# A change to a kernel

A Trainium2 kernel in Tile for eight cores. Each change is traced through the code before it is run; then its result is given, and at the end why.

## The inputs

From the reference program:

~~~python
kernel_name = 'mk_sandwich_d1_jaxref_r8_614a85'
_drawn_inputs = setup_float32
def setup_float32(seed: int=0):
    np.random.seed(seed)
    _w = jnp.asarray
    def _L0_attn_setup():
        import jax, jax.numpy as jnp
        import numpy as np
        DIM = 128
        key = jax.random.key(0)
        kx, kw = jax.random.split(key)
        x = jax.random.normal(kx, (4, 256, DIM), dtype=jnp.float32)
        W_qkv = jax.random.normal(kw, (3 * DIM, DIM), dtype=jnp.float32) * DIM ** (-0.5)
        return {'x': x, 'W_qkv': W_qkv}
    _L0_attn_in = _L0_attn_setup()
    def _L0_ffn_setup():
        import jax, jax.numpy as jnp
        import numpy as np
        D_IN, D_HID = (128, 512)
        def _ternary(key, shape):
            return jax.random.randint(key, shape, -1, 2).astype(jnp.float32)
        def _tlin(x, w, s):
            return jnp.einsum('bsi,oi->bso', x, w) * s
        key = jax.random.key(0)
        ks = jax.random.split(key, 12)
        inv = lambda fan: 1.0 / np.sqrt(fan).astype(np.float32)
        return {'x': jax.random.normal(ks[0], (4, 256, D_IN), dtype=jnp.float32), 'w1_w': _ternary(ks[1], (D_HID, D_IN)), 'w1_s': jax.random.uniform(ks[2], (D_HID,), dtype=jnp.float32) * inv(D_IN), 'w2_w': _ternary(ks[3], (D_HID, D_IN)), 'w2_s': jax.random.uniform(ks[4], (D_HID,), dtype=jnp.float32) * inv(D_IN), 'h1_w': _ternary(ks[5], (D_HID, D_HID)), 'h1_s': jax.random.uniform(ks[6], (D_HID,), dtype=jnp.float32) * inv(D_HID), 'h2_w': _ternary(ks[7], (D_HID, D_HID)), 'h2_s': jax.random.uniform(ks[8], (D_HID,), dtype=jnp.float32) * inv(D_HID), 'w3_w': _ternary(ks[9], (D_IN, D_HID)), 'w3_s': jax.random.uniform(ks[10], (D_IN,), dtype=jnp.float32) * inv(D_HID)}
    _L0_ffn_in = _L0_ffn_setup()
    _d = {'L0_attn_x': _L0_attn_in['x'], 'L0_attn_W_qkv': _L0_attn_in['W_qkv'], 'L0_ffn_w1_w': _L0_ffn_in['w1_w'], 'L0_ffn_w1_s': _L0_ffn_in['w1_s'], 'L0_ffn_w2_w': _L0_ffn_in['w2_w'], 'L0_ffn_w2_s': _L0_ffn_in['w2_s'], 'L0_ffn_h1_w': _L0_ffn_in['h1_w'], 'L0_ffn_h1_s': _L0_ffn_in['h1_s'], 'L0_ffn_h2_w': _L0_ffn_in['h2_w'], 'L0_ffn_h2_s': _L0_ffn_in['h2_s'], 'L0_ffn_w3_w': _L0_ffn_in['w3_w'], 'L0_ffn_w3_s': _L0_ffn_in['w3_s']}
    _x0 = _d['L0_attn_x']
    _d['L0_attn_x'] = jax.random.normal(jax.random.fold_in(jax.random.key(0), 1), (8, 256, 128), dtype=_x0.dtype)
    del _x0
    return _d
def setup_float32(seed=0):
    import zlib
    import numpy as np
    out = dict(_drawn_inputs(seed))
    spreads = {}
    factors = {}
    for name, (base, spread) in spreads.items():
        noise = np.random.default_rng([zlib.crc32(name.encode()), seed]).standard_normal(out[name].shape)
        drawn = base * np.exp(spread * noise) if base else spread * noise
        out[name] = jnp.asarray(drawn.astype(out[name].dtype))
    for name, factor in factors.items():
        out[name] = (out[name] * factor).astype(out[name].dtype)
    return out
def setup_inputs():
    return {k: jnp.asarray(v).astype(jnp.bfloat16) for k, v in setup_float32(0).items()}
~~~

## The kernel

This version passes the check below.

~~~python
import math
from concourse import bass, mybir
from concourse.kernels.custom_comms.operand import get_peer_info
from concourse.libnrt import PhysicalAddress
F32 = mybir.dt.float32
BF16 = mybir.dt.bfloat16
I32 = mybir.dt.int32
ALU = mybir.AluOpType
ACT = mybir.ActivationFunctionType
AX = mybir.AxisListType
ENG = mybir.EngineType
EPS = 1e-5
GROUPS = [list(range(8))]
def input_shard_spec():
    return {"L0_attn_x": (("core_a", "core_b", "hbm"), None, None)}
def kernel(tc, ins, outs):
    nc = tc.nc
    with (
        tc.sbuf_pool(name="const", bufs=1) as cp,
        tc.sbuf_pool(name="wk", bufs=2) as wk,
        tc.psum_pool(name="ps", bufs=1) as ps,
    ):
        every = cp.tile([128, 8, 256], BF16, name="every")
        with tc.manual_schedule():
            fin, ffn = attention(tc, nc, ins, cp, wk, ps)
            with tc.collective(replica_groups=GROUPS, shared_outs=[every[:]], sems=2) as cc:
                ffn()
                gather(tc, nc, cc, every, fin, outs[0])
def eps_columns():
    left = 128 * EPS
    cols = []
    for i in range(3):
        step = 2.0 ** (math.floor(math.log2(left ** 0.5)) - 7)
        e = step * math.floor(left ** 0.5 / step)
        cols.append(e)
        left -= e * e
    return cols
def root_of(arm):
    for pnc in range(8):
        pa = PhysicalAddress(arm.pa.node_id, arm.pa.rid, pnc)
        if pa.to_logical() == arm.logical - arm.logical % 8:
            return pa
    raise ValueError(arm)
def gather(tc, nc, cc, every, fin, out):
    for arm in tc.SwitchCoreId([ENG.Pool, ENG.SP], n=128):
        rank = arm.logical % 8
        root = root_of(arm)
        to = get_peer_info(arm.pa, root)
        if rank:
            for t in range(2):
                cc.remote_dma(every[:, rank, 128 * t:128 * t + 128], fin[:, t], remote_sem=cc.sems[rank // 4],
                              pid=to.peer_pid, routing_id=to.peer_routing_id, dma_engine_mask=to.peer_dma_mask)
            continue
        cc.wait_entry_barrier(synchronizes=[])
        nc.sync.dma_start(out=out[0].rearrange("(p t) d -> p t d", t=2), in_=fin[:])
        arrivals = [0, 0]
        for pnc in range(8):
            pa = PhysicalAddress(arm.pa.node_id, arm.pa.rid, pnc)
            if pa.to_logical() % 8:
                arrivals[pa.to_logical() % 8 // 4] += 2 * get_peer_info(pa, root).peer_dma_mask.bit_count()
        for g, rows in enumerate((slice(1, 4), slice(4, 8))):
            cc.wait_inc(cc.sems[g], arrivals[g], acquire=[every[:, rows]])
            nc.sync.dma_start(out=out[rows].rearrange("r (p t) d -> p r (t d)", t=2), in_=every[:, rows])
def attention(tc, nc, ins, cp, wk, ps):
    V = nc.vector
    A = nc.scalar
    T = nc.tensor
    G = nc.gpsimd
    S = nc.sync
    wqkv = ins["L0_attn_W_qkv"]
    def bank(i, shape, name, dtype=F32):
        return ps.tile(shape, dtype, name=name, tag=f"bank{i}")
    xt = cp.tile([128, 2, 128], BF16, name="xt")
    S.dma_start(out=xt[:], in_=ins["L0_attn_x"][0].rearrange("(p t) d -> p t d", t=2))
    wq = cp.tile([128, 3, 128], BF16, name="wq")
    A.dma_start(out=wq[:], in_=wqkv[:, :].rearrange("(j e) d -> e j d", j=3))
    w3 = cp.tile([128, 512], BF16, name="w3")
    A.preload_act_table_set("natural_log_exp_and_others")
    A.dma_start(out=w3[:], in_=ins["L0_ffn_w3_w"][:, :])
    wT = {n: cp.tile([128, 1 if n[0] == "w" else 4, 512], BF16, name=n + "T") for n in ("h1", "w1", "w2", "h2")}
    for n in wT:
        S.dma_start_transpose(out=wT[n][:], in_=ins[f"L0_ffn_{n}_w"][:, :])
    ones = cp.tile([128, 512], BF16, name="ones")
    V.memset(ones[:, 0:128], 1.0)
    V.memset(ones[:, 128:512], 1.0)
    epst = cp.tile([128, 1], F32, name="epst")
    V.memset(epst[:], EPS)
    vaug = cp.tile([128, 2, 132], BF16, name="vaug")
    for i, e in enumerate(eps_columns()):
        V.memset(vaug[:, :, 128 + i:129 + i], e)
    V.memset(vaug[:, :, 131:132], 1.0)
    ident = cp.tile([128, 128], BF16, name="ident")
    G.affine_select(out=ident[:], in_=ones[:, 0:128], compare_op=ALU.is_equal, fill=0.0, base=0,
                    pattern=[[-1, 128]], channel_multiplier=1)
    cen = cp.tile([128, 128], BF16, name="cen")
    V.tensor_scalar(cen[:], ident[:], -1.0 / 128, None, ALU.add)
    s3 = cp.tile([128, 1], BF16, name="s3")
    sb = {n: cp.tile([128, 512], BF16, name=n + "s") for n in wT}
    for n in wT:
        G.dma_start(out=sb[n][:], in_=ins[f"L0_ffn_{n}_s"][:].rearrange("(o c) -> o c", o=1).broadcast_to([128, 512]))
    G.dma_start(out=s3[:], in_=ins["L0_ffn_w3_s"][:].rearrange("(p c) -> p c", c=1))
    ws = {n: cp.tile(list(wT[n].shape), BF16, name=n + "w") for n in wT}
    def scale(eng, n, k):
        eng.tensor_tensor(ws[n][:, k], wT[n][:, k], sb[n][:], ALU.mult)
    wb = bank(7, [128, 512], "wb")
    def heat(n, cols=512):
        for _ in range(n):
            T.matmul(wb[:, 0:cols], ones[:, 0:128], ones[:, 0:cols], start=True, stop=True)
    mv1 = cp.tile([128, 2, 2], F32, name="mv1")
    l1 = wk.tile([128, 2], F32, name="l1")
    r1 = wk.tile([128, 2], F32, name="r1")
    st1 = [wk.tile([128, 6], F32, name="st1") for _ in range(2)]
    V.bn_stats(out=st1[0][:], in_=xt[:, 0])
    V.bn_stats(out=st1[1][:], in_=xt[:, 1])
    for t in range(2):
        V.bn_aggr(out=mv1[:, t], in_=st1[t][:])
    for t in range(2):
        A.activation(l1[:, t:t + 1], mv1[:, t, 1:2], ACT.Ln, bias=epst[:])
    for t in range(2):
        A.activation(r1[:, t:t + 1], l1[:, t:t + 1], ACT.Exp, scale=-0.5)
    negm = wk.tile([128, 2], F32, name="negm")
    V.tensor_scalar(negm[:], mv1[:, :, 0], -1.0, None, ALU.mult)
    v1e = wk.tile([128, 2], F32, name="v1e")
    V.tensor_scalar(v1e[:], mv1[:, :, 1], 1.0 + EPS, None, ALU.add)
    heat(5)
    m_ps = bank(0, [128, 128], "m_ps")
    T.matmul(m_ps[:], wq[:, 0], wq[:, 1], start=True, stop=True)
    wv_ps = bank(6, [128, 128], "wv_ps")
    T.matmul(wv_ps[:], wq[:, 2], cen[:], start=True, stop=True)
    msb = cp.tile([128, 128], BF16, name="msb")
    A.mul(msb[:], m_ps[:], 128.0 ** -0.5)
    heat(1, 512)
    heat(2, 128)
    xh = wk.tile([128, 2, 128], BF16, name="xh")
    xhT = cp.tile([128, 2, 128], BF16, name="xhT")
    tT = cp.tile([128, 2, 128], BF16, name="tT")
    for t in range(2):
        V.tensor_scalar(xh[:, t], xt[:, t], mv1[:, t, 0:1], r1[:, t:t + 1], ALU.subtract, ALU.mult)
    for t in range(2):
        xhT_ps = bank(2 + t, [128, 128], f"xhT_ps{t}", BF16)
        T.transpose(xhT_ps[:], xh[:, t], ident[:])
        (V.tensor_copy if t else A.copy)(xhT[:, t], xhT_ps[:])
    for t in range(2):
        t_ps = bank(4 + t, [128, 128], f"t_ps{t}")
        T.matmul(t_ps[:], msb[:], xhT[:, t], start=True, stop=True)
        (V.tensor_copy if t else A.copy)(tT[:, t], t_ps[:])
    heat(1, 320)
    wvT = cp.tile([128, 128], BF16, name="wvT")
    A.copy(wvT[:], wv_ps[:])
    xc = cp.tile([128, 2, 128], F32, name="xc")
    for t in range(2):
        A.activation(xc[:, t], xt[:, t], ACT.Identity, bias=negm[:, t:t + 1])
    s_ps = []
    st_ps = []
    for h in range(2):
        s_ps.append(bank(h, [128, 2, 128], f"s_ps{h}"))
        T.matmul(s_ps[h][:], tT[:, h], xhT[:], start=True, stop=True)
    v_ps = bank(6, [128, 2, 128], "v_ps")
    for t in range(2):
        T.matmul(v_ps[:, t], xhT[:, t], wvT[:], start=True, stop=True)
    for h in range(2):
        st_ps.append(bank(2 + h, [128, 2, 128], f"st_ps{h}"))
        for m in range(2):
            T.matmul(st_ps[h][:, m], xhT[:, m], tT[:, h], start=(m == 0), stop=False)
    A.copy(vaug[:, :, 0:128], v_ps[:])
    d3 = cp.tile([128, 128], BF16, name="d3")
    w3T = cp.tile([128, 4, 128], BF16, name="w3T")
    scale(G, "h1", 1)
    scale(G, "h1", 2)
    scale(G, "w1", 0)
    scale(G, "h1", 3)
    G.tensor_scalar(d3[:], cen[:], s3[:], 1.0, ALU.mult, ALU.mult)
    mx = [wk.tile([128, 1], F32, name="mx") for _ in range(2)]
    dg = [wk.tile([128, 128], BF16, name="dg") for _ in range(2)]
    for h in range(2):
        V.reduce_max(out=mx[h][:], in_=s_ps[h][:].rearrange("p a b -> p (a b)"), axis=AX.X)
    for h in range(2):
        V.tensor_scalar(dg[h][:], ident[:], mx[h][:], -1.0, ALU.mult, ALU.mult)
    scale(V, "h1", 0)
    scale(V, "w2", 0)
    pT = []
    for h in range(2):
        for m in range(2):
            T.matmul(st_ps[h][:, m], ones[:, 0:128], dg[h][:], start=False, stop=(m == 1))
        pT.append(wk.tile([128, 2, 128], BF16, name="pT"))
        A.activation(pT[h][:], st_ps[h][:], ACT.Exp)
    u = []
    ua = []
    for h in range(2):
        ua.append(bank((6, 2)[h], [128, 131], f"ua{h}"))
        u.append(bank(h, [128, 132], f"u{h}"))
        for m in range(2):
            T.matmul(ua[h][:], pT[h][:, m], vaug[:, m, 0:131], start=(m == 0), stop=(m == 1))
        for m in range(2):
            T.matmul(u[h][:], pT[h][:, m], vaug[:, m], start=(m == 0), stop=(m == 1))
    mu = wk.tile([128, 2], F32, name="mu")
    l2 = wk.tile([128, 2], F32, name="l2")
    r2 = wk.tile([128, 2], F32, name="r2")
    i2 = wk.tile([128, 2], F32, name="i2")
    q2 = wk.tile([128, 2], F32, name="q2")
    cr = wk.tile([128, 2], F32, name="cr")
    b3 = wk.tile([128, 2], F32, name="b3")
    l3 = wk.tile([128, 2], F32, name="l3")
    r3 = wk.tile([128, 2], F32, name="r3")
    hs = [slice(h, h + 1) for h in range(2)]
    for h in range(2):
        sq = wk.tile([128, 131], BF16, name="sq")
        A.activation(sq[:], ua[h][:], ACT.Square, scale=128.0 ** -0.5, accum_out=mu[:, hs[h]])
    for h in range(2):
        A.activation(l2[:, hs[h]], mu[:, hs[h]], ACT.Ln)
    for h in range(2):
        A.activation(r2[:, hs[h]], l2[:, hs[h]], ACT.Exp, scale=-0.5)
    for h in range(2):
        V.tensor_scalar(q2[:, hs[h]], u[h][:, 131:132], u[h][:, 131:132], -EPS, ALU.mult, ALU.mult)
        if h:
            V.reciprocal(out=i2[:], in_=mu[:])
        uc = wk.tile([128, 128], F32, name="uc")
        V.scalar_tensor_tensor(uc[:], u[h][:, 0:128], 2.0 / 128, xc[:, h], ALU.mult, ALU.mult, accum_out=cr[:, hs[h]])
    for h in range(2):
        V.scalar_tensor_tensor(b3[:, hs[h]], q2[:, hs[h]], i2[:, hs[h]], v1e[:, hs[h]], ALU.mult, ALU.add)
    for h in range(2):
        A.activation(l3[:, hs[h]], cr[:, hs[h]], ACT.Ln, scale=r2[:, hs[h]], bias=b3[:, hs[h]])
    for h in range(2):
        A.activation(r3[:, hs[h]], l3[:, hs[h]], ACT.Exp, scale=-0.5)
    A.preload_act_table_set("silu_and_others")
    x2c = cp.tile([128, 2, 128], BF16, name="x2c")
    for h in range(2):
        V.scalar_tensor_tensor(x2c[:, h], u[h][:, 0:128], r2[:, hs[h]], xc[:, h], ALU.mult, ALU.add)
    nT = cp.tile([128, 2, 128], BF16, name="nT")
    n = []
    heat(16, 128)
    n_ps = [bank(3, [128, 128], "n_ps0", BF16), bank(7, [128, 128], "n_ps1", BF16)]
    for t in range(2):
        xn = wk.tile([128, 128], BF16, name="xn")
        V.tensor_scalar(xn[:], x2c[:, t], r3[:, t:t + 1], None, ALU.mult)
        T.transpose(n_ps[t][:], xn[:], ident[:])
    for t in range(2):
        V.tensor_copy(nT[:, t], n_ps[t][:])
    fin = cp.tile([128, 2, 128], BF16, name="fin")
    def ffn():
        for k in range(2):
            scale(G, "h2", k)
        a1 = []
        a2 = []
        for h in range(2):
            a1.append(bank((5, 6)[h], [128, 4, 128], f"a1_{h}"))
            a2.append(bank((2, 3)[h], [128, 4, 128], f"a2_{h}"))
            for c in range(4):
                T.matmul(a1[h][:, c], ws["w1"][:, 0, 128 * c:128 * c + 128], nT[:, h], start=True, stop=True)
            for c in range(4):
                T.matmul(a2[h][:, c], ws["w2"][:, 0, 128 * c:128 * c + 128], nT[:, h], start=True, stop=True)
        x2 = cp.tile([128, 2, 128], F32, name="x2")
        for h in range(2):
            V.scalar_tensor_tensor(x2[:, h], u[h][:, 0:128], r2[:, hs[h]], xt[:, h], ALU.mult, ALU.add)
        act = []
        for h in range(2):
            hh = wk.tile([128, 4, 128], BF16, name="hh")
            sg = wk.tile([128, 4, 128], BF16, name="sg")
            for cs in ((slice(0, 1), slice(1, 2), slice(2, 4)) if h == 0 else (slice(0, 2), slice(2, 4))):
                A.activation(sg[:, cs], a1[h][:, cs], ACT.Silu)
                V.tensor_tensor(hh[:, cs], a2[h][:, cs], sg[:, cs], ALU.mult)
            act.append(hh)
        for k in range(2, 4):
            scale(V, "h2", k)
        A.preload_act_table_set("gelu_and_others")
        def hidden(w, rhs, name, banks, k_outer, middle=None):
            where = {}
            for i, lo, hi in banks:
                t = bank(i, [128, hi - lo, 128], f"{name}{lo}")
                for c in range(lo, hi):
                    where[c] = (t, c - lo, c == lo, c == hi - 1)
            order = [(k, c) for k in range(4) for c in range(4)] if k_outer else [(k, c) for c in range(4) for k in range(4)]
            for i, (k, c) in enumerate(order):
                if i == 12 and middle:
                    middle()
                t, j, first, last = where[c]
                T.matmul(t[:, j], w[:, k, 128 * c:128 * c + 128], rhs[:, k], start=(k == 0 and (first or not k_outer)),
                         stop=(k == 3 and (last or not k_outer)))
            return [(where[lo][0][:], lo, hi) for _, lo, hi in banks]
        def gelu(pieces, name):
            g = wk.tile([128, 4, 128], BF16, name=name)
            for piece, lo, hi in pieces:
                A.activation(g[:, lo:hi], piece, ACT.Gelu)
            return g
        def outp(g, y):
            for k in range(4):
                T.matmul(y[:], g[:, k], w3T[:, k], start=(k == 0), stop=(k == 3))
        g1 = []
        g2 = []
        p = hidden(ws["h1"], act[0], "b1_0", ((0, 0, 2), (1, 2, 4)), True)
        g1.append(gelu(p, "g1_0"))
        p = hidden(ws["h1"], act[1], "b1_1", ((4, 0, 2), (7, 2, 4)), True)
        g1.append(gelu(p, "g1_1"))
        p3 = bank(5, [128, 4, 128], "p3")
        for k in range(4):
            T.matmul(p3[:, k], w3[:, 128 * k:128 * k + 128], d3[:], start=True, stop=True)
        V.tensor_copy(w3T[:], p3[:])
        p = hidden(ws["h2"], g1[0], "b2_0", ((2, 0, 2), (6, 2, 4)), True)
        g2.append(gelu(p, "g2_0"))
        y = [bank(4, [128, 128], "y0"), bank(7, [128, 128], "y1")]
        p = hidden(ws["h2"], g1[1], "b2_1", ((3, 0, 1), (0, 1, 2), (1, 2, 3), (5, 3, 4)), False,
                   lambda: outp(g2[0], y[0]))
        g2.append(gelu(p, "g2_1"))
        A.preload_act_table_set("natural_log_exp_and_others")
        outp(g2[1], y[1])
        ys = []
        mv4 = wk.tile([128, 2, 2], F32, name="mv4")
        for h in range(2):
            st4 = wk.tile([128, 6], F32, name="st4")
            ysb = wk.tile([128, 128], F32, name="ysb")
            V.bn_stats(out=st4[:], in_=y[h][:])
            V.tensor_copy(ysb[:], y[h][:])
            V.bn_aggr(out=mv4[:, h], in_=st4[:])
            ys.append(ysb)
        l4 = wk.tile([128, 2], F32, name="l4")
        r4 = wk.tile([128, 2], F32, name="r4")
        A.activation(l4[:], mv4[:, :, 1], ACT.Ln, bias=epst[:])
        A.activation(r4[:], l4[:], ACT.Exp, scale=-0.5)
        for h in range(2):
            V.scalar_tensor_tensor(fin[:, h], ys[h][:], r4[:, h:h + 1], x2[:, h], ALU.mult, ALU.add)
    return fin, ffn
~~~

## The check

Each version is built for the chip and then run in the instruction-level simulator with its race detector on. The run must end, and the outputs must be finite and agree with the reference within bounds. A version can fail by a data race, a semaphore race, a deadlock, NaN or inf, wrong values, a read of memory that it has not written, or a refusal by the build. The simulator fills memory that was never written with NaN and refuses most reads of bytes that still belong to an earlier tile. Tile gives a tile its slot at its first write; tiles of one tag take their slots in the order in which the code first writes them, while other ready work may be reordered; a deadlock over slots is found when the kernel is built.

## Change 1, to the kernel above

~~~diff
--- before.py
+++ after.py
@@ -103,9 +103,9 @@
     def scale(eng, n, k):
         eng.tensor_tensor(ws[n][:, k], wT[n][:, k], sb[n][:], ALU.mult)
     wb = bank(7, [128, 512], "wb")
-    def heat(n, cols=512):
+    def heat(n, cols=512, rhs=ones):
         for _ in range(n):
-            T.matmul(wb[:, 0:cols], ones[:, 0:128], ones[:, 0:cols], start=True, stop=True)
+            T.matmul(wb[:, 0:cols], ones[:, 0:128], rhs[:, 0:cols], start=True, stop=True)
     mv1 = cp.tile([128, 2, 2], F32, name="mv1")
     l1 = wk.tile([128, 2], F32, name="l1")
     r1 = wk.tile([128, 2], F32, name="r1")
@@ -177,7 +177,6 @@
     for h in range(2):
         V.tensor_scalar(dg[h][:], ident[:], mx[h][:], -1.0, ALU.mult, ALU.mult)
     scale(V, "h1", 0)
-    scale(V, "w2", 0)
     pT = []
     for h in range(2):
         for m in range(2):
@@ -214,8 +213,10 @@
         V.tensor_scalar(q2[:, hs[h]], u[h][:, 131:132], u[h][:, 131:132], -EPS, ALU.mult, ALU.mult)
         if h:
             V.reciprocal(out=i2[:], in_=mu[:])
-        uc = wk.tile([128, 128], F32, name="uc")
+        uc = wk.tile([128, 128], BF16, name="uc")
         V.scalar_tensor_tensor(uc[:], u[h][:, 0:128], 2.0 / 128, xc[:, h], ALU.mult, ALU.mult, accum_out=cr[:, hs[h]])
+        if not h:
+            heat(15, 128, uc)
     for h in range(2):
         V.scalar_tensor_tensor(b3[:, hs[h]], q2[:, hs[h]], i2[:, hs[h]], v1e[:, hs[h]], ALU.mult, ALU.add)
     for h in range(2):
@@ -226,20 +227,25 @@
     x2c = cp.tile([128, 2, 128], BF16, name="x2c")
     for h in range(2):
         V.scalar_tensor_tensor(x2c[:, h], u[h][:, 0:128], r2[:, hs[h]], xc[:, h], ALU.mult, ALU.add)
+    x2 = cp.tile([128, 2, 128], F32, name="x2")
+    def residual(h):
+        V.scalar_tensor_tensor(x2[:, h], u[h][:, 0:128], r2[:, hs[h]], xt[:, h], ALU.mult, ALU.add)
+    residual(0)
     nT = cp.tile([128, 2, 128], BF16, name="nT")
     n = []
-    heat(16, 128)
-    n_ps = [bank(3, [128, 128], "n_ps0", BF16), bank(7, [128, 128], "n_ps1", BF16)]
+    n_ps = [bank(3, [128, 128], "n_ps0", BF16), bank(4, [128, 128], "n_ps1", BF16)]
     for t in range(2):
         xn = wk.tile([128, 128], BF16, name="xn")
         V.tensor_scalar(xn[:], x2c[:, t], r3[:, t:t + 1], None, ALU.mult)
         T.transpose(n_ps[t][:], xn[:], ident[:])
+    heat(2, 128)
     for t in range(2):
         V.tensor_copy(nT[:, t], n_ps[t][:])
     fin = cp.tile([128, 2, 128], BF16, name="fin")
     def ffn():
         for k in range(2):
             scale(G, "h2", k)
+        scale(V, "w2", 0)
         a1 = []
         a2 = []
         for h in range(2):
@@ -249,9 +255,7 @@
                 T.matmul(a1[h][:, c], ws["w1"][:, 0, 128 * c:128 * c + 128], nT[:, h], start=True, stop=True)
             for c in range(4):
                 T.matmul(a2[h][:, c], ws["w2"][:, 0, 128 * c:128 * c + 128], nT[:, h], start=True, stop=True)
-        x2 = cp.tile([128, 2, 128], F32, name="x2")
-        for h in range(2):
-            V.scalar_tensor_tensor(x2[:, h], u[h][:, 0:128], r2[:, hs[h]], xt[:, h], ALU.mult, ALU.add)
+        residual(1)
         act = []
         for h in range(2):
             hh = wk.tile([128, 4, 128], BF16, name="hh")
@@ -287,9 +291,9 @@
                 T.matmul(y[:], g[:, k], w3T[:, k], start=(k == 0), stop=(k == 3))
         g1 = []
         g2 = []
-        p = hidden(ws["h1"], act[0], "b1_0", ((0, 0, 2), (1, 2, 4)), True)
+        p = hidden(ws["h1"], act[0], "b1_0", ((4, 0, 2), (7, 2, 4)), True)
         g1.append(gelu(p, "g1_0"))
-        p = hidden(ws["h1"], act[1], "b1_1", ((4, 0, 2), (7, 2, 4)), True)
+        p = hidden(ws["h1"], act[1], "b1_1", ((0, 0, 2), (1, 2, 4)), True)
         g1.append(gelu(p, "g1_1"))
         p3 = bank(5, [128, 4, 128], "p3")
         for k in range(4):
@@ -297,8 +301,8 @@
         V.tensor_copy(w3T[:], p3[:])
         p = hidden(ws["h2"], g1[0], "b2_0", ((2, 0, 2), (6, 2, 4)), True)
         g2.append(gelu(p, "g2_0"))
-        y = [bank(4, [128, 128], "y0"), bank(7, [128, 128], "y1")]
-        p = hidden(ws["h2"], g1[1], "b2_1", ((3, 0, 1), (0, 1, 2), (1, 2, 3), (5, 3, 4)), False,
+        y = [bank(0, [128, 128], "y0"), bank(1, [128, 128], "y1")]
+        p = hidden(ws["h2"], g1[1], "b2_1", ((3, 0, 1), (4, 1, 2), (7, 2, 3), (5, 3, 4)), False,
                    lambda: outp(g2[0], y[0]))
         g2.append(gelu(p, "g2_1"))
         A.preload_act_table_set("natural_log_exp_and_others")
~~~

### Trace

1. The diff, hunk by hunk.
   - `heat` gains `rhs=ones`; the matmul still writes `wb`, bank 7.
   - `scale(V, "w2", 0)` leaves the softmax part.
   - `uc` becomes BF16 (pool `wk`, tag `uc`, 2 slots); `heat(15, 128, uc)` follows the h=0 write.
   - `x2` (pool `cp`, 1024 bytes per partition) and `residual` move ahead of `nT`; `residual(0)` runs there.
   - `heat(16, 128)` goes; `n_ps1` moves from bank 7 to bank 4; `heat(2, 128)` follows the transposes.
   - `scale(V, "w2", 0)` enters `ffn`; `residual(1)` replaces the two-trip loop.
   - `b1_0` takes banks 4 and 7, `b1_1` banks 0 and 1; `y` takes 0 and 1; `b2_1` takes 3, 4, 7, 5.

2. `heat` default. `rhs=ones` is evaluated at the `def`, after `ones` is made and both memsets are written. `heat(5)` reads 512 columns, `heat(1, 320)` 320; both fit in [128, 512]. These calls behave as before.

3. `heat(15, 128, uc)`. Is every byte of `uc` written? `V.scalar_tensor_tensor(uc[:], u[h][:, 0:128], ...)` writes all 128 columns, and the matmul reads `rhs[:, 0:128]`. The moving operand is BF16 against BF16 `ones`, K = 128, N = 128, 512 bytes of one bank. At F32 the operands would have differed in type; the diff changes the type in the same hunk. Tile puts the read after write between VectorE and TensorE under a semaphore, since both go through the tile.
   The `heat` call sits inside the loop, so `uc` is the h=0 tile. The h=1 trip takes the second slot, and no third `uc` is ever written, so the reads hold up nothing later.

4. Does the BF16 output harm the sum? `accum_out=cr[:, hs[h]]` targets `cr`, F32. The Trainium skill's VectorE page gives the compute as FP32 internally, and the kept output `uc` feeds only warm-up matmuls. Even if the sum took rounded products, `cr` would move by a relative rounding of individual terms at about 2^-9, and it enters only a variance beside `b3` and the Square sum. A refusal for low precision would look at the accumulator, which is F32; `sq` in this kernel also pairs a BF16 output with an F32 accumulator, though on ScalarE. The exact builder check for the VectorE form is not printed, so a little doubt stays.

5. Could the fifteen matmuls block TensorE? They wait for the h=0 `uc`, which needs `u[0]` from earlier TensorE matmuls and `xc` from ScalarE. Nothing VectorE does before that write needs a later TensorE instruction: `q2` at h=0 reads `u[0]` only. VectorE's h=1 work needs `u[1]`, issued before the heat too. There is no cycle.

6. Bank 7. `wb` is written by all heats and read by nobody. Formerly `n_ps1` followed it; now its last write is `heat(2, 128)`, and the next tile of the tag is `b1_02`, written by TensorE in `hidden`. Both are TensorE writes in program order with no reader between, and no heat comes after. The slot frees without waiting on later work.

7. Bank 4. Its tiles are now `t_ps0`, `n_ps1`, `b1_00`, `b2_11`. `t_ps0` is read by `A.copy(tT[:, 0])`, long before. `n_ps1` is BF16, 256 bytes per partition, written by `T.transpose` and read by `V.tensor_copy(nT[:, 1])`. `b1_00` needs that copy finished; its operand `act[0]` comes after `a1`, which itself needs `nT`, and Tile guards the slot as well. `heat(2, 128)` sits in bank 7 while VectorE reads banks 3 and 4, so no two engines share a bank.

8. Banks 0 and 1. Tiles from `u0`/`u1` on: `u0`/`u1`, then `b1_10`/`b1_12`, then `y0`/`y1`. The last reads of `u` are `residual(0)` for `u[0]` and `residual(1)` for `u[1]`. Is `residual(1)` behind something that needs `b1_1`? On VectorE it comes after the `w2` scale and before the `hh` products; `b1_1` needs `act[1]`, later still. The slot wait therefore points backwards.
   `y0` is first written in `middle`, at i = 12. It needs `b1_10` read by ScalarE's `gelu(p, "g1_1")`, issued before the `g2_0` gelu that `outp(g2[0], y[0])` also needs. `y1` follows the `g2_1` gelu. The ScalarE order g1_0, g1_1, g2_0, g2_1 satisfies each.

9. `b2_1` on banks 3, 4, 7, 5, with `k_outer` False: c=0 in bank 3 (after `a2_1`, read by VectorE), c=1 in bank 4 and c=2 in bank 7 (after the `g1_0` gelu), c=3 in bank 5 (after `V.tensor_copy(w3T[:], p3[:])`). The readers are all issued ahead. Each column has `start` at k=0. The interleaved `y0` group lives in bank 0, apart from all four.

10. Accumulation bits for `b1_0` in banks 4 and 7. With `k_outer` True, k=0 gives c=0 start True, c=1 start False, c=2 True, c=3 False. By the Trainium skill's PSUM page, a start clears bits over the whole bank for the written quadrants, so c=1 finds clear bits and overwrites; k=1..3 then add. Stale `wb` data in bank 7 and transposed data in bank 4 are thus replaced. `b1_1` in banks 0 and 1 follows the same four-step pattern, over old `u` bytes.

11. `w2`. Its sole writer is now `scale(V, "w2", 0)`, traced in `ffn` before the `a2` matmuls that read `ws["w2"][:, 0, ...]`, under the same name. Sources `wT["w2"]` and `sb["w2"]` are loaded early. On VectorE it follows the `nT` copies; those wait on transposes, which wait on `xn`, not on `a2`. The first VectorE op needing `a2` is `hh`, after it. `h1` column 0 keeps its scale in the old place.

12. `x2`. `residual(0)` writes x2[:, 0], `residual(1)` writes x2[:, 1]; `fin` reads both. `ffn` no longer assigns `x2`, so the name resolves to the enclosing one, set before `ffn` is called. Operands `r2`, `u`, `xt`, `hs` all exist by then. One PSUM input and one SBUF tensor input is legal for VectorE. The SBUF total does not grow: `x2` moves and `uc` halves.

13. The collective. `gather`, its two semaphores, `every` and `fin` are untouched; `fin` is still written by the same two VectorE instructions, so arrival counts and waits stand.

14. Weighing. No race, missing writer or cycle emerged. The riskiest new access is `b1_1` writing banks 0 and 1 over `u`; `residual(1)`, traced on VectorE before `act[1]` exists, closes it. The BF16 `uc` beside `accum_out` is the only place where an unprinted builder check could interfere. The forecast is that the version passes.

Verdict before the run: it passes the check (chance of passing: 88 in 100).

### Result

The version passed the check.

## Why change 1 passed

A near version read memory that it had not written, or went out of bounds:

~~~text
concourse.bass_interp.WorkerFailure: Worker process crashed during simulation: 1 (exit code 1), 2 (exit code 1), 3 (exit code 1), 4 (exit code 1), 5 (exit code 1), 6 (exit code 1), 7 (exit code 1), 8 (exit code 1)
Worker 1 raised RuntimeError: Attempt to read data for sbuf tensor w2w_147 (id: 26) accessed memory that's uninitialized
(The other workers' errors are in this exception's `raised`, and on stderr.)
~~~

From that version to this one:

~~~diff
--- before.py
+++ after.py
@@ -246,4 +246,5 @@
         for k in range(2):
             scale(G, "h2", k)
+        scale(V, "w2", 0)
         a1 = []
         a2 = []
@@ -255,5 +256,4 @@
             for c in range(4):
                 T.matmul(a2[h][:, c], ws["w2"][:, 0, 128 * c:128 * c + 128], nT[:, h], start=True, stop=True)
-        scale(V, "w2", 0)
         residual(1)
         act = []
~~~

The change takes `scale(V, "w2", 0)` out of the softmax part, so the only writer of `ws["w2"]` now has to stand somewhere before its first reader. In this version it is the line right after the `h2` scales at the top of `ffn`, ahead of the loop that issues `T.matmul(a2[h][:, c], ws["w2"][:, 0, 128 * c:128 * c + 128], nT[:, h], start=True, stop=True)`. Tile derives a read-after-write dependency from the order in which the code issues the accesses; a write issued after the read cannot feed it.

The near version had the same `scale` line after the matmuls, just before `residual(1)`. There the `a2` matmuls read the tile with no write before them, and the simulator stopped with "sbuf tensor w2w_147 ... accessed memory that's uninitialized"; `w2w` is the name given by `name=n + "w"` for `n = "w2"`. The two versions differ in that one line's place alone.

In the early place the scale waits on nothing late: its sources are `wT["w2"]` and `sb["w2"]`, and the VectorE work before it, the `nT` copies, does not need `a2`. The rule comes from the code and the message: the write must be issued before the first read.

On a chip. No chip run of this version is shown, and a pass in the simulator leaves that open.

The trace in hindsight. The forecast was right. Step 11 decided it: it names the sole writer of `w2`, places it before the `a2` matmuls and finds no circular wait; the near version's message confirms that this order was the live risk. Step 14 ranked `b1_1` over `u` as the riskiest access, whereas the one shown by a run to break is the `w2` order; that is a weighing, not a wrong fact. The pass settles the doubt in steps 4 and 14: the build accepts a BF16 `uc` beside an F32 `accum_out`. Step 4 rested there on an unprinted builder check, and said so.

To carry over. When a change moves a tile's only writer into a later block, find the first read of that tile in code order and check that the writer is still issued before it, then that the writer waits on nothing which needs that read.
